# Closing stage of the feed-forward block: partial-sum loads split over two DMA queues, and the final layer norm and residual spread over ScalarE, GpSimd and VectorE

A Trainium2 kernel in raw Bass, reviewed for correctness before it was run.

## The reference

~~~python
import numpy as np
import jax
import jax.numpy as jnp
def _softmax(x, axis=-1):
    return jax.nn.softmax(x, axis=axis)
def _gelu(x):
    return jax.nn.gelu(x, approximate=True)
def _silu(x):
    return jax.nn.silu(x)
def _sigmoid(x):
    return jax.nn.sigmoid(x)
def _layernorm(x, axis=-1, eps=1e-05):
    m = jnp.mean(x, axis=axis, keepdims=True)
    v = jnp.var(x, axis=axis, keepdims=True)
    return (x - m) / jnp.sqrt(v + eps)
def _scatter_add(tgt, idx, src, axis=0):
    return tgt.at[idx].add(src)
def _segment_sum(src, seg, n):
    return jax.ops.segment_sum(src, seg, n)
kernel_name = 'mk_sandwich_d1_jaxref_r8_a65bbf'
def setup_inputs(seed: int=0):
    np.random.seed(seed)
    _w = jnp.asarray
    def _L0_attn_setup():
        import math
        import jax, jax.numpy as jnp
        import numpy as np
        D_MODEL = 256
        NUM_HEADS = 16
        D_HEAD = D_MODEL // NUM_HEADS
        THETA = 10000.0
        def _rope_tables(seq_len, d_head):
            idx = jnp.arange(0, d_head, 2, dtype=jnp.float32)
            inv_freq = THETA ** (-idx / d_head)
            angles = jnp.arange(seq_len, dtype=jnp.float32)[:, None] * inv_freq[None, :]
            return (jnp.cos(angles), jnp.sin(angles))
        def _apply_rope(x, cos, sin):
            B, H, S, d = x.shape
            xp = x.reshape(B, H, S, d // 2, 2)
            xe, xo = (xp[..., 0], xp[..., 1])
            rot = jnp.stack([xe * cos - xo * sin, xe * sin + xo * cos], axis=-1)
            return rot.reshape(B, H, S, d)
        key = jax.random.key(seed)
        k_x, k_q, k_k, k_v, k_o = jax.random.split(key, 5)
        std = math.sqrt(2.0 / (D_MODEL + D_MODEL))
        x = jax.random.normal(k_x, (4, 256, D_MODEL), dtype=jnp.float32)
        Wq = jax.random.normal(k_q, (D_MODEL, D_MODEL), dtype=jnp.float32) * std
        Wk = jax.random.normal(k_k, (D_MODEL, D_MODEL), dtype=jnp.float32) * std
        Wv = jax.random.normal(k_v, (D_MODEL, D_MODEL), dtype=jnp.float32) * std
        Wo = jax.random.normal(k_o, (D_MODEL, D_MODEL), dtype=jnp.float32) * std
        return {'x': x, 'Wq': Wq, 'Wk': Wk, 'Wv': Wv, 'Wo': Wo}
    _L0_attn_in = _L0_attn_setup()
    def _L0_ffn_setup():
        import jax, jax.numpy as jnp
        import numpy as np
        B, S, H = (4, 128, 256)
        E, K, I, SI = (16, 4, 176, 704)
        def _silu_mul(gu, inter):
            return jax.nn.silu(gu[:, :inter]) * gu[:, inter:]
        key = jax.random.key(seed)
        ks = jax.random.split(key, 7)
        s = 0.02
        return {'hidden_states': jax.random.normal(ks[0], (B, S, H), jnp.float32), 'gate_w': jax.random.normal(ks[1], (E, H), jnp.float32) * s, 'expert_gate_up': jax.random.normal(ks[2], (E, 2 * I, H), jnp.float32) * s, 'expert_down': jax.random.normal(ks[3], (E, H, I), jnp.float32) * s, 'shared_gate_up': jax.random.normal(ks[4], (2 * SI, H), jnp.float32) * s, 'shared_down': jax.random.normal(ks[5], (H, SI), jnp.float32) * s, 'shared_gate_vec': jax.random.normal(ks[6], (1, H), jnp.float32) * s}
    _L0_ffn_in = _L0_ffn_setup()
    _d = {'L0_attn_x': _L0_attn_in['x'], 'L0_attn_Wq': _L0_attn_in['Wq'], 'L0_attn_Wk': _L0_attn_in['Wk'], 'L0_attn_Wv': _L0_attn_in['Wv'], 'L0_attn_Wo': _L0_attn_in['Wo'], 'L0_ffn_gate_w': _L0_ffn_in['gate_w'], 'L0_ffn_expert_gate_up': _L0_ffn_in['expert_gate_up'], 'L0_ffn_expert_down': _L0_ffn_in['expert_down'], 'L0_ffn_shared_gate_up': _L0_ffn_in['shared_gate_up'], 'L0_ffn_shared_down': _L0_ffn_in['shared_down'], 'L0_ffn_shared_gate_vec': _L0_ffn_in['shared_gate_vec']}
    _x0 = _d['L0_attn_x']
    _d['L0_attn_x'] = jax.random.normal(jax.random.fold_in(jax.random.key(seed), 1), (4, 512, 256), dtype=_x0.dtype)
    del _x0
    return _d
def reference(L0_attn_x, L0_attn_Wq, L0_attn_Wk, L0_attn_Wv, L0_attn_Wo, L0_ffn_gate_w, L0_ffn_expert_gate_up, L0_ffn_expert_down, L0_ffn_shared_gate_up, L0_ffn_shared_down, L0_ffn_shared_gate_vec):
    def _L0_attn_ref(x, Wq, Wk, Wv, Wo):
        import math
        import jax, jax.numpy as jnp
        import numpy as np
        D_MODEL = 256
        NUM_HEADS = 16
        D_HEAD = D_MODEL // NUM_HEADS
        THETA = 10000.0
        def _rope_tables(seq_len, d_head):
            idx = jnp.arange(0, d_head, 2, dtype=jnp.float32)
            inv_freq = THETA ** (-idx / d_head)
            angles = jnp.arange(seq_len, dtype=jnp.float32)[:, None] * inv_freq[None, :]
            return (jnp.cos(angles), jnp.sin(angles))
        def _apply_rope(x, cos, sin):
            B, H, S, d = x.shape
            xp = x.reshape(B, H, S, d // 2, 2)
            xe, xo = (xp[..., 0], xp[..., 1])
            rot = jnp.stack([xe * cos - xo * sin, xe * sin + xo * cos], axis=-1)
            return rot.reshape(B, H, S, d)
        B, S, D = x.shape
        H, dh = (NUM_HEADS, D_HEAD)
        def proj(W):
            y = jnp.einsum('bsi,oi->bso', x, W)
            return y.reshape(B, S, H, dh).transpose(0, 2, 1, 3)
        q, k, v = (proj(Wq), proj(Wk), proj(Wv))
        cos, sin = _rope_tables(S, dh)
        q = _apply_rope(q, cos, sin)
        k = _apply_rope(k, cos, sin)
        scores = jnp.einsum('bhqd,bhkd->bhqk', q.astype(jnp.float32), k.astype(jnp.float32)) / math.sqrt(dh)
        causal = jnp.tril(jnp.ones((S, S), dtype=bool))
        scores = jnp.where(causal, scores, jnp.finfo(jnp.float32).min)
        probs = jax.nn.softmax(scores, axis=-1).astype(v.dtype)
        attn = jnp.einsum('bhqk,bhkd->bhqd', probs, v)
        attn = attn.transpose(0, 2, 1, 3).reshape(B, S, D)
        return jnp.einsum('bsi,oi->bso', attn, Wo)
    def _L0_ffn_ref(hidden_states, gate_w, expert_gate_up, expert_down, shared_gate_up, shared_down, shared_gate_vec):
        import jax, jax.numpy as jnp
        import numpy as np
        B, S, H = (4, 128, 256)
        E, K, I, SI = (16, 4, 176, 704)
        def _silu_mul(gu, inter):
            return jax.nn.silu(gu[:, :inter]) * gu[:, inter:]
        orig_shape = hidden_states.shape
        x = hidden_states.reshape(-1, H)
        router_logits = x @ gate_w.T
        routing_probs = jax.nn.softmax(router_logits.astype(jnp.float32), axis=-1)
        topk_w, topk_idx = jax.lax.top_k(routing_probs, K)
        topk_w = topk_w / topk_w.sum(axis=-1, keepdims=True)
        topk_w = topk_w.astype(x.dtype)
        combine = (jax.nn.one_hot(topk_idx, E, dtype=x.dtype) * topk_w[..., None]).sum(1)
        shared = _silu_mul(x @ shared_gate_up.T, SI) @ shared_down.T
        shared = shared * jax.nn.sigmoid(x @ shared_gate_vec.T)
        def step(acc, ew):
            w_gu, w_d, cw = ew
            h = _silu_mul(x @ w_gu.T, I)
            return (acc + h @ w_d.T * cw[:, None], None)
        acc0 = jnp.zeros_like(x)
        sparse, _ = jax.lax.scan(step, acc0, (expert_gate_up, expert_down, combine.T))
        return (shared + sparse).reshape(orig_shape)
    x = L0_attn_x
    x = x + _layernorm(_L0_attn_ref(_layernorm(x, axis=-1), L0_attn_Wq, L0_attn_Wk, L0_attn_Wv, L0_attn_Wo), axis=-1)
    x = x + _layernorm(_L0_ffn_ref(_layernorm(x, axis=-1), L0_ffn_gate_w, L0_ffn_expert_gate_up, L0_ffn_expert_down, L0_ffn_shared_gate_up, L0_ffn_shared_down, L0_ffn_shared_gate_vec), axis=-1)
    return x
_drawn_inputs = setup_inputs
def setup_inputs(seed=0):
    import zlib
    import numpy as np
    out = dict(_drawn_inputs(seed))
    spreads = {}
    factors = {}
    for name, (base, spread) in spreads.items():
        noise = np.random.default_rng([zlib.crc32(name.encode()), seed]).standard_normal(out[name].shape)
        drawn = base * np.exp(spread * noise) if base else spread * noise
        out[name] = jnp.asarray(drawn.astype(out[name].dtype))
    for name, factor in factors.items():
        out[name] = (out[name] * factor).astype(out[name].dtype)
    return out
~~~

## The kernel before

This version passed the check below.

Parts that the change does not touch are left out, as marked.

~~~python
from contextlib import ExitStack
import concourse.bass as bass
from concourse import mybir
P = 128
B, S, D = 4, 512, 256
H, DH = 16, 16
TB = S // P
NT = B * TB
KT = D // P
E, K, I, SI = 16, 4, 176, 704
EPS = 1e-5
SLOTS = 6
SR = SLOTS * DH
MR = 3
QR = SR + MR
OCT = 8
QUAD = 4
GC = E + 1
GU = 2 * KT * P
SH = -(-SI // P)
LCOLS = KT * 2 * I + D
SCOLS = LCOLS + D
WCOLS = SCOLS + LCOLS
PAGES = (B * S * K - E) // P + E
ORDER_S = [0, B - 1, 1, 2]
XROW = D + E + 1
XIN, YOUT, ACCS = 12, 4, 2
PACE = 2
NEG = -1e30
ALU = mybir.AluOpType
ACT = mybir.ActivationFunctionType
AX = mybir.AxisListType
# ... lines 33 to 35 left out
Q_HI, Q_MID, Q_LOW = slice(0, 3), slice(3, 6, 2), 4
K_HI, K_MID, K_LOW = slice(2, 5), slice(0, 6, 5), 1
SLOT_HI, SLOT_MID = 2, 5
MAXU = [(0, 0, 8, 4), (1, 0, 4, 2), (1, 4, 4, 2)] + [(i, h, 2, 1) for i in (2, 3) for h in range(0, OCT, 2)]
SCU = [(0, 0, 2), (0, 2, 2), (1, 0, 2), (1, 2, 2), (2, 0, 4), (3, 0, 4)]
SC_LAST = [1, 3, 4, 5]
A_USERS = {"max": "D", "mturn": "A", "score": "A", "norm": "D", "turn1": "AD"}
P_USERS = {"turn": "AD", "qk": "D", "v": "A", "stack": "A"}
M_USERS = {"wo": "A", "turn2": "AD", "logit": "A", "lturn": "D"}
P_KINDS = {"xn", "turn", "qk", "v", "rot", "high", "split", "stack"}
M_KINDS = {"wo", "stat", "add", "xn2", "turn2", "logit", "lturn"}
def users_of(item):
    if item[0] == "stack" and item[2] == 3:
        return "D"
    return A_USERS.get(item[0]) or M_USERS.get(item[0]) or P_USERS.get(item[0], "")
def apart(eng):
    eng.nop(nofuse=True)
ORDER = [
# ... lines 54 to 72 left out
AP_ORDER = [
# ... lines 74 to 91 left out
P_ORDER = [
# ... lines 93 to 99 left out
AM_ORDER = [
# ... lines 101 to 134 left out
FREE = {"a": 0, "aA": 1, "aD": 1, "p": 0, "pA": 0, "pD": 0}
A_RING, P_RING = 2, 2
# ... lines 137 to 144 left out
def attention_block(nc, t, x_in, wqkv_in, wo_in, gw_in, rope_in, ids_in):
    with ExitStack() as ctx:
        def sb(name, shape, dt=F32):
            return ctx.enter_context(nc.sbuf_tensor(name, shape, dt))
        def sem(name):
            return ctx.enter_context(nc.semaphore(name))
        a_ps = ctx.enter_context(nc.psum_tensor("a_ps", [P, A_RING, 2, 512], F32))
        a16 = a_ps[:].rearrange("p r b n -> p r (b n)").bitcast(BF16)
        p_ps = ctx.enter_context(nc.psum_tensor("p_ps", [P, P_RING, 512], F32))
        p16 = p_ps[:].bitcast(BF16)
        att_ps = ctx.enter_context(nc.psum_tensor("att_ps", [P, 2, 512], F32))
# ... lines 156 to 164 left out
        QT = sb("QT", [P, 2, H, S], BF16)
        KTt = sb("KTt", [P, 2, H, S], BF16)
        V = sb("V", [P, TB, H, 2 * DH])
# ... lines 168 to 240 left out
        def unit(seg, item):
            ring, n = seg.index[item]
            return (seg.start[ring] + n) % (A_RING if ring == "a" else P_RING)
        def wait_unit(eng, seg, item):
            ring = seg.index[item][0]
            eng.wait_ge(ready[ring], seg.at(ring, item))
        def run(eng, emit):
            for n, seg in enumerate(segments()):
                a = n - 1 if n > 0 else None
# ... lines 250 to 257 left out
        def slots(ap):
            return ap.rearrange("p h (s d) -> p h s d", d=DH)
        def move_stack(eng, copy, sem_used, seg, item, p):
            s, c = item[1:]
            wait_unit(eng, seg, item)
            dst = (QT if c < 2 else KTt)[0:SR, p % 2, (c % 2) * OCT:(c % 2 + 1) * OCT, s * P:(s + 1) * P]
            copy(dst, p16[0:SR, unit(seg, item), :].rearrange("p (h n) -> p h n", h=OCT)).then_inc(sem_used, 1)
        @block.sync
        def _(sp):
# ... lines 267 to 276 left out
            sp.dma_start(t["xs"].rearrange("(n p) d -> p n d", p=P),
                         zeros[:].unsqueeze(1).to_broadcast([P, PAGES, XROW])).then_inc(t["xs_zeroed"], 16)
            sp.dma_start(t["acc"][0][NT * P:, :], zeros[:, 0:D]).then_inc(t["xs_zeroed"], 16)
            for i in range(1, ACCS):
                sp.dma_start(t["acc"][i].rearrange("(n p) d -> p n d", p=P),
# ... lines 282 to 290 left out
            run(sp, emit)
            sp.wait_ge(t["xs_zeroed"], 16 * (ACCS + 1))
        @block.gpsimd
        def _(pool):
            def scales(n):
                c = slice(0, TB) if n == 0 else slice(TB, NT)
                pool.wait_ge(var_ready, n + 1)
                pool.tensor_scalar(rs[:, c], mv[:, c, 1], EPS, None, ALU.add).then_inc(eps_added, 1)
                pool.wait_ge(eps_added, n + 1)
                pool.tensor_tensor(rs[:, c], rs[:, c], power[:, 0:c.stop - c.start], ALU.pow).then_inc(root_ready, 1)
            pool.memset(ident[:], 1.0).then_inc(pool_const, 1)
            pool.memset(causal[:], 0.0).then_inc(pool_const, 1)
# ... lines 303 to 321 left out
            def emit(seg, item, a, p, m):
# ... lines 323 to 343 left out
                elif kind in ("stat", "add"):
                    n = m * 2 + (kind == "add") + 1
                    pool.wait_ge(mvar_ready, n)
                    pool.tensor_scalar(mrs[:], mmv[:, :, 1], EPS, None, ALU.add).then_inc(meps_added, 1)
                    pool.wait_ge(meps_added, n)
                    pool.tensor_tensor(mrs[:], mrs[:], power[:, 0:TB], ALU.pow).then_inc(mroot_ready, 1)
# ... lines 350 to 359 left out
        def _(act):
# ... lines 361 to 363 left out
            def emit(seg, item, a, p, m):
# ... lines 365 to 399 left out
                elif kind == "score":
# ... lines 401 to 405 left out
                    if old >= 0:
                        act.wait_ge(pv_done, (a * QUAD + old // len(SCU)) * TB + SCU[old % len(SCU)][0] + 1)
                    src = a_ps[:, unit(seg, item)]
                    dst = probs[:, (q * len(SCU) + u) % 4, 0:nh * w]
                    if j == 1:
                        src, dst = src[:, :, 0:w], dst.rearrange("p (h n) -> p h n", h=nh)
                    else:
                        src = src.rearrange("p b n -> p (b n)")[:, 0:nh * w]
                    nc.scalar.activation(dst, src, ACT.Exp, scale=float(DH) ** -0.5).then_inc(a_act, 1)
                elif kind == "copy":
                    n = item[1]
# ... lines 417 to 435 left out
        def _(dve):
# ... lines 437 to 452 left out
            dve.wait_ge(root_ready, 1)
            def moments(rows, before):
                for s in range(TB):
                    ins = nc.vector.bn_stats(mstats[:, s, :], rows[:, s, :])
# ... lines 457 to 461 left out
            def emit(seg, item, a, p, m):
                kind = item[0]
                if kind == "xn":
# ... lines 465 to 471 left out
                    nc.vector.tensor_scalar(xn[:, s % 2, :], xr, mean, scale, ALU.subtract,
                                            ALU.mult).then_inc(xn_ready, 1)
                    if a is None and s == 1:
                        dve.wait_ge(w_hi, 1)
# ... lines 476 to 524 left out
                elif kind == "msplit":
                    g = item[1]
                    o = slice(g * OCT, (g + 1) * OCT)
                    base = (a * 2 + g) * 3
                    dve.wait_ge(a_dve, seg.at("aD", ("max", g, len(MAXU) - 1)))
                    nc.vector.tensor_copy(nparts[:, :, g, 0, :], nmax[:, :, o]).then_inc(nparts_step, 1)
                    dve.wait_ge(nparts_step, base + 1)
# ... lines 532 to 538 left out
                elif kind == "norm":
# ... lines 540 to 546 left out
                    nc.vector.tensor_tensor(
                        attn[:, :, n % 2 * QUAD * DH:(n % 2 + 1) * QUAD * DH].rearrange("p s (a d) -> p s a d", a=QUAD),
                        o[:, :, :, 0:DH], rsum[:, n % 2].unsqueeze(3).to_broadcast([P, TB, QUAD, DH]),
                        ALU.mult).then_inc(a_dve, 1)
                elif kind == "turn1":
                    dve.wait_ge(a_act, seg.at("aA", item))
# ... lines 553 to 558 left out
                elif kind == "add":
                    dve.wait_ge(mroot_ready, m * 2 + 1)
                    nc.vector.scalar_tensor_tensor(out=mshift[:], in0=mmv[:, :, 0], scalar=-1.0, in1=mrs[:],
                                                   op0=ALU.mult, op1=ALU.mult).then_inc(mstep, 1)
                    for s in range(TB):
                        row = m * TB + s
# ... lines 565 to 593 left out
        def _(pe):
# ... lines 595 to 609 left out
            def emit(seg, item, a, p, m):
# ... lines 611 to 640 left out
                elif kind == "max":
                    g, u = item[1:]
                    if g == 0 and u == 0:
                        pe.wait_ge(p_act, seg.start["pA"])
                        pe.wait_ge(p_dve, seg.start["pD"])
                        pe.wait_ge(ones_set, 2 if a == 0 else 3)
                        pe.wait_ge(w_lo, 3)
                    r = take(seg, item)
# ... lines 649 to 679 left out
                elif kind == "pv":
                    q, j = item[1:]
                    pe.wait_ge(masked, (a * QUAD + q) * len(SCU) + SC_LAST[j] + 1)
                    if j == 0:
                        if q == 0:
# ... lines 685 to 743 left out
            run(pe, emit)
def products(nc, out, left, right, first, last):
    for i, (l, r) in enumerate(((0, 0), (0, 1), (1, 0))):
        ins = nc.tensor.matmul(out, left[l], right[r], start=first and i == 0, stop=last and i == 2)
    return ins
def ffn_block(nc, t, wsh_in, wex_in, cst_in, cst16_in, out):
    with ExitStack() as ctx:
        def sb(name, shape, dt=F32):
            return ctx.enter_context(nc.sbuf_tensor(name, shape, dt))
        def sem(name):
            return ctx.enter_context(nc.semaphore(name))
        def pb(name, shape):
            return ctx.enter_context(nc.psum_tensor(name, shape, F32))
# ... lines 757 to 783 left out
        ctx.enter_context(nc.sbuf_tensor("w_rest", [P, w_top - nc.sbuf_base], mybir.dt.uint8))
# ... lines 785 to 828 left out
        stats = sb("ystats", [P, 2, TB, 6])
        mv = sb("ymv", [P, 2, TB, 2])
        rs = sb("yrs", [P, 2, TB])
        shift = sb("yshift", [P, 2, TB])
        power = sb("ypower", [P, TB])
        wo_ready = sem("wo_ready")
# ... lines 835 to 876 left out
        order_ready = sem("order_ready")
        xin_in = [sem(f"xin_in{i}") for i in range(XIN)]
        r_turned = sem("r_turned")
        r_xhi = sem("r_xhi")
        r_xlo = sem("r_xlo")
        r_gu = sem("r_gu")
        r_silu = sem("r_silu")
        r_h = sem("r_h")
        r_hturned = sem("r_hturned")
        r_hhi = sem("r_hhi")
        r_hlo = sem("r_hlo")
        r_down = sem("r_down")
        r_y = sem("r_y")
        r_sel = sem("r_sel")
        y_added = [sem(f"y_added{i}") for i in range(ACCS)]
        total_in = [sem(f"total_in{b}") for b in range(B)]
        c_step = sem("c_step")
        y_var = sem("y_var")
        y_eps = sem("y_eps")
        y_root = sem("y_root")
        y_out = sem("y_out")
        out_stored = sem("out_stored")
        EXPERT0 = 6
        PARTS = (slice(0, NT // 2), slice(NT // 2, NT))
        NSTEP = B * SH
        LATE_X = 4
        RANK0, TURN_L, RANK1, TABLE = 2, 5, 10, 13
        NEXT_X = {LATE_X: 1, 9: 2, 15: 3}
        block = ctx.enter_context(nc.Block())
        @block.sync
        def _(sp):
            def load_stage(i, src, cols):
                sp.dma_start(stage[:, i % 2, 0:cols], src).then_inc(stage_in[i % 2], 16)
            load_stage(0, wsh_in[0], GU + D)
            load_stage(1, wsh_in[1], GU + D)
            sp.dma_start(cst[:], cst_in).then_inc(cst_in_sem, 16)
            sp.dma_start(cst16[:], cst16_in).then_inc(cst_in_sem, 16)
            for i in range(2, SH):
                sp.wait_ge(slo_done, i - 1)
                load_stage(i, wsh_in[i], GU + D)
            def expert(k):
                if k < 2:
                    sp.wait_ge(slo_done, SH - 1 + k)
                else:
                    sp.wait_ge(w_ready, k - 1)
                load_stage(SH + k, wex_in[bass.ds(which[k], 1)].rearrange("o p n -> (o p) n"), SCOLS)
            def store_shared(i):
                sp.wait_ge(y_copied, i + 1)
                b = ORDER_S[i]
                sp.dma_start(acc[0][b * S:(b + 1) * S, :].rearrange("(n p) d -> p n d", p=P),
                             yst[:, i % 2]).then_inc(ysh_stored[i % 2], 16)
            sp.wait_ge(order_ready, 1)
            which = []
            for k in range(0, E, 8):
                which.extend(nc.values_load_multi_w_load_instructions(
                    order_i[0:1, k:k + 8], engines=[mybir.EngineType.SP], min_val=0, max_val=E - 1)[1])
            for k in range(early):
                expert(k)
            for i in range(B - 1):
                store_shared(i)
            expert(early)
            expert(early + 1)
            store_shared(B - 1)
            for i in range(PACE):
                sp.wait_ge(scattered[i], 16 * (NT * K // PACE))
            sp.wait_ge(x2_turned, B)
            for q in range(PAGES):
                if q >= XIN:
                    sp.wait_ge(y_added[(q - XIN) % ACCS], 16 * ((q - XIN) // ACCS + 1))
                sp.dma_start(xin[:, q % XIN, :], xs[q * P:(q + 1) * P, :]).then_inc(xin_in[q % XIN], 16)
                k = early + 2 + (q - 6) // 2
                if q >= 6 and q % 2 == 0 and k < E:
                    expert(k)
            for i in range(ACCS):
                sp.wait_ge(y_added[i], 16 * len(range(i, PAGES, ACCS)))
            sp.wait_ge(r_y, PAGES)
            for b in range(B):
                rows = slice(b * S, (b + 1) * S)
                for a in range(ACCS):
                    to = added[:, a - 1] if a else total
                    sp.dma_start(to[:, b * TB:(b + 1) * TB, :], acc[a][rows, :].rearrange("(n p) d -> p n d", p=P)
                                 ).then_inc(total_in[b], 16)
            for b in range(B):
                sp.wait_ge(y_out, b + 1)
                sp.dma_start(out[:, b * TB:(b + 1) * TB, :], total[:, b * TB:(b + 1) * TB, :]).then_inc(out_stored, 16)
            sp.wait_ge(out_stored, 16 * B)
        @block.gpsimd
        def _(pool):
            pool.memset(count[:], 0.0).then_inc(const_set, 1)
            pool.memset(power[:], -0.5).then_inc(const_set, 1)
            pool.memset(h[:], 0.0).then_inc(h_zeroed, 1)
            pool.wait_ge(const_set, 2)
            def shared_low(i):
                pool.wait_ge(shi_done, i + 1)
                pool.tensor_tensor(sw_lo[:, i, :], stage[:, i % 2, 0:GU + D], sw_hi[:, i, :].bitcast(F32),
                                   ALU.subtract).then_inc(slo_done, 1)
            def root(n, var_sem, var, eps_sem, root_sem, to):
                pool.wait_ge(var_sem, n + 1)
                pool.tensor_scalar(to, var, EPS, None, ALU.add).then_inc(eps_sem, 1)
                pool.wait_ge(eps_sem, n + 1)
                pool.tensor_tensor(to, to, power[:], ALU.pow).then_inc(root_sem, 1)
            shared_low(0)
            root(0, fm_var, mmv[:, :, 1], fm_eps, fm_root, mrs[:])
            shared_low(1)
            root(1, fm_var, mmv[:, :, 1], fm_eps, fm_root, mrs[:])
            for i in range(2, SH):
                shared_low(i)
            pool.wait_ge(t["xs_zeroed"], 16 * (ACCS + 1))
            for part in range(2):
                pool.wait_ge(idx_ready, part + 1)
                if part:
                    pool.wait_ge(fm_normed, 1)
                for i in range(PARTS[part].start, PARTS[part].stop):
                    for k in range(K):
                        n = i * K + k
                        if k == 0:
                            pool.wait_ge(down_done, 4 + i)
                        pool.indirect_dma_start(
                            out=xs[:, :], out_offset=bass.IndirectOffsetOnAxis(ap=idx[:, i, k:k + 1], axis=0),
                            in_=xrow[:, i, :], in_offset=None, bounds_check=PAGES * P - 1,
                            oob_is_err=False).then_inc(scattered[n % PACE], 16)
            for i in range(2):
                pool.wait_ge(ysh_stored[i], 16 * (B // 2))
            for p in range(PAGES):
                a = p % ACCS
                pool.wait_ge(r_y, p + 1)
                if p >= ACCS:
                    pool.wait_ge(y_added[a], 16 * (p // ACCS))
                pool.indirect_dma_start(
                    out=acc[a][:, :], out_offset=bass.IndirectOffsetOnAxis(
                        ap=xin[:, p % XIN, XROW - 1:XROW].bitcast(mybir.dt.uint32), axis=0),
                    in_=yout[:, p % YOUT, :], in_offset=None, bounds_check=(NT + 1) * P - 1,
                    oob_is_err=True, compute_op=ALU.add).then_inc(y_added[a], 16)
            for b in range(B):
                root(b, y_var, mv[:, b % 2, :, 1], y_eps, y_root, rs[:, b % 2])
        @block.scalar
        def _(act):
            def exponentials(part):
                o = PARTS[part]
                act.wait_ge(centred, part + 1)
                nc.scalar.activation(eprob[:, o, E:GC], logit[:, o, E:GC], ACT.Exp, scale=-1.0).then_inc(exp_ready, 1)
                nc.scalar.activation(eprob[:, o, 0:E], eprob[:, o, 0:E], ACT.Exp).then_inc(exp_ready, 1)
            def shared_high(i):
                act.wait_ge(stage_in[i % 2], 16 * (i // 2 + 1))
                nc.scalar.copy(sw_hi[:, i, :], stage[:, i % 2, 0:GU + D]).then_inc(shi_done, 1)
            def expert_high(k):
                n = SH + k
                act.wait_ge(stage_in[n % 2], 16 * (n // 2 + 1))
                nc.scalar.copy(w_all[:, E - 1 - k, 0:SCOLS], stage[:, n % 2, :]).then_inc(ehi_done, 1)
            def x2_high(i):
                act.wait_ge(x2_turned, i + 1)
                if i >= 2:
                    act.wait_ge(up_ready, (i - 1) * SH)
                nc.scalar.copy(x2T_hi[:, i % 2], m_ps[:]).then_inc(x2_hi, 1)
            act.wait_ge(wo_ready, 1)
            nc.scalar.copy(mix[:], y_ps[:]).then_inc(mix_copied, 1)
            x2_high(0)
# ... lines 1034 to 1040 left out
            for n in range(NSTEP):
# ... lines 1042 to 1054 left out
                if n % SH == SH - 1:
                    i = n // SH
                    act.wait_ge(down_done, n + 1)
                    if i >= 2:
                        act.wait_ge(ysh_stored[i % 2], 16 * (i // 2))
                    act.wait_ge(sig_ready, 1 + (i in (1, 3)) if i < 2 else 2)
                    for s in range(TB):
                        row = ORDER_S[i] * TB + s
                        ins = nc.scalar.activation(yst[:, i % 2, s, :], y_ps[:, s, :], ACT.Copy,
                                                   scale=comb[:, row, E:GC])
                    ins.then_inc(y_copied, 1)
                if 0 <= n - EXPERT0 < early:
                    expert_high(n - EXPERT0)
            act.wait_ge(down_done, NSTEP)
            for i in range(2):
                act.wait_ge(ysh_stored[i], 16 * (B // 2))
            for p in range(-2, PAGES + 2):
                if 0 <= p < PAGES:
                    act.wait_ge(r_gu, p + 1)
                    if p >= 2:
                        act.wait_ge(r_h, p - 1)
                    nc.scalar.activation(rsilu[:, p % 2, :], gate_ps[:, p % 2, 0:I], ACT.Silu).then_inc(r_silu, 1)
                q = p + 2
                if q < PAGES:
                    act.wait_ge(r_turned, q + 1)
                    if q >= 2:
                        act.wait_ge(r_gu, q - 1)
                    nc.scalar.copy(xT_hi[:, q % 2], m_ps[:, q % 2, 0:D].rearrange("p (k n) -> p k n", k=KT)
                                   ).then_inc(r_xhi, 1)
                q = p - 1
                if 0 <= q < PAGES:
                    act.wait_ge(r_hturned, q + 1)
                    if q >= 2:
                        act.wait_ge(r_down, q - 1)
                    nc.scalar.copy(hT_hi[:, q % 2], up_ps[:, q % 2, 0:D].rearrange("p (k n) -> p k n", k=2)
                                   ).then_inc(r_hhi, 1)
                q = p - 2
                if 0 <= q < PAGES:
                    act.wait_ge(r_down, q + 1)
                    act.wait_ge(r_sel, q // 2 + 1)
                    if q >= YOUT:
                        act.wait_ge(y_added[q % ACCS], 16 * ((q - YOUT) // ACCS + 1))
                    nc.scalar.activation(yout[:, q % YOUT, :], y_ps[:, q % 2 * 2, :], ACT.Copy,
                                         scale=wsel[:, q // 2 % 4, q % 2:q % 2 + 1]).then_inc(r_y, 1)
                if p >= 0 and p % 2 == 0 and early + p // 2 < E:
                    expert_high(early + p // 2)
        @block.vector
        def _(dve):
            links = 0
            def link(ins):
                nonlocal links
                links += 1
                ins.then_inc(step_done, 1)
                dve.wait_ge(step_done, links)
            z = E // 2
            def route(part):
                o = PARTS[part]
                wide = [P, o.stop - o.start, E]
                def over(ap):
                    return ap.unsqueeze(2).to_broadcast(wide)
                link(nc.vector.tensor_reduce(big[:, 0, o], logit[:, o, 0:E], AX.X, ALU.max))
                nc.vector.tensor_tensor(eprob[:, o, 0:E], logit[:, o, 0:E], over(big[:, 0, o]),
                                        ALU.subtract).then_inc(centred, 1)
                yield
                dve.wait_ge(exp_ready, 2 * part + 2)
                nc.vector.tensor_reduce(big[:, 1, o], eprob[:, o, 0:E], AX.X, ALU.add)
                link(nc.vector.tensor_scalar(crest[:, o, E], eprob[:, o, E], 1.0, None, ALU.add))
                nc.vector.reciprocal(big[:, 2, o], big[:, 1, o])
                nc.vector.reciprocal(comb[:, o, E], crest[:, o, E]).then_inc(sig_ready, 1)
                dve.wait_ge(sig_ready, part + 1)
                link(nc.vector.tensor_tensor(prob[:, o], eprob[:, o, 0:E], over(big[:, 2, o]), ALU.mult))
                for i in range(o.start, o.stop):
                    ins = nc.vector.max(top[:, i, :], prob[:, i, :])
# ... lines 1128 to 1141 left out
                link(nc.vector.scalar_tensor_tensor(out=same[:, o], in0=crest[:, o, 0:E], scalar=K + 0.5,
                                                    in1=same[:, o], op0=ALU.is_lt, op1=ALU.mult))
                link(nc.vector.tensor_tensor(more[:, o], more[:, o], same[:, o], ALU.add))
                nc.vector.tensor_copy(mask16[:, o], more[:, o]).then_inc(mask_ready, 1)
                yield
            def combination(part):
                o = PARTS[part]
                wide = [P, o.stop - o.start, E]
                def over(ap):
                    return ap.unsqueeze(2).to_broadcast(wide)
                link(nc.vector.tensor_tensor(crest[:, o, 0:E], more[:, o], prob[:, o], ALU.mult))
                link(nc.vector.tensor_reduce(big[:, 0, o], crest[:, o, 0:E], AX.X, ALU.add))
                link(nc.vector.reciprocal(big[:, 1, o], big[:, 0, o]))
                link(nc.vector.tensor_tensor(xrow[:, o, D:D + E], crest[:, o, 0:E], over(big[:, 1, o]), ALU.mult))
                yield
            def filled(part):
# ... lines 1158 to 1162 left out
            def earlier():
# ... lines 1164 to 1167 left out
                link(nc.vector.tensor_tensor(cmp[:], of_j, of_i, ALU.is_equal))
                link(nc.vector.tensor_tensor(cmp[:], cmp[:], lower, ALU.mult))
                link(nc.vector.tensor_tensor(before[:], before[:], cmp[:], ALU.add))
            def ahead(to, counts):
                link(nc.vector.tensor_tensor(cmp[:], before[:], counts.unsqueeze(1).to_broadcast([P, E, E]), ALU.mult))
                link(nc.vector.tensor_reduce(to, cmp[:], AX.X, ALU.add))
            def chosen_slots(part):
                o = PARTS[part]
                for i in range(o.start, o.stop):
                    ins = nc.vector.max(top[:, i, :], key[:, i, :])
                link(ins)
                nc.vector.tensor_scalar(idx[:, o, :], top[:, o, 0:K], -1.0, None, ALU.add).then_inc(idx_ready, 1)
            rank0 = m_ps[:, 0, 0:(NT // 2 + 1) * E].rearrange("p (n e) -> p n e", e=E)
            rank1 = m_ps[:, 1, 0:(NT // 2 + 1) * E].rearrange("p (n e) -> p n e", e=E)
            def first_slots():
# ... lines 1183 to 1206 left out
                link(nc.vector.tensor_reduce(order[:], cmp[:], AX.X, ALU.add))
                nc.vector.tensor_scalar(order_i[:], order[0:1, :], -1.0, None, ALU.add).then_inc(order_ready, 1)
                yield
            def last_slots():
# ... lines 1211 to 1254 left out
            def after_attention():
                def moments(rows, n):
                    for s in range(TB):
                        ins = nc.vector.bn_stats(mstats[:, s, :], rows[:, s, :])
# ... lines 1259 to 1267 left out
                nc.vector.scalar_tensor_tensor(out=mshift[:], in0=mmv[:, :, 0], scalar=-1.0, in1=mrs[:],
                                               op0=ALU.mult, op1=ALU.mult).then_inc(fm_step, 1)
                for s in range(TB):
                    row = last_rows.start + s
# ... lines 1272 to 1302 left out
            def hidden(n):
                dve.wait_ge(silu_done, n + 1)
                dve.wait_ge(up_ready, n + 1)
                nc.vector.tensor_tensor(hid[:, n % 2, :], silu[:, n % 2, :], up_ps[:, n % 2, :],
                                        ALU.mult).then_inc(hid_done, 1)
            mixing, routing, routing_last = after_attention(), route(0), route(1)
            slots0, slots1, tabling = first_slots(), last_slots(), table()
# ... lines 1310 to 1336 left out
            def select(m):
                pages_of = range(2 * m, min(2 * m + 2, PAGES))
                n = len(pages_of)
                for q in pages_of:
                    dve.wait_ge(xin_in[q % XIN], 16 * (q // XIN + 1))
# ... lines 1342 to 1344 left out
                link(nc.vector.tensor_tensor(picked[:, m % 2, 0:n], xin[:, at:at + n, D:D + E],
                                             onehot[:, 2 * m:2 * m + n, :], ALU.mult))
                nc.vector.tensor_reduce(wsel[:, m % 4, 0:n], picked[:, m % 2, 0:n], AX.X, ALU.add).then_inc(r_sel, 1)
            for p in range(-2, PAGES + 1):
                if 0 <= p < PAGES:
                    dve.wait_ge(r_silu, p + 1)
                    if p >= 2:
                        dve.wait_ge(r_hturned, p - 1)
                    else:
                        dve.wait_ge(h_zeroed, 1)
                    nc.vector.tensor_tensor(h[:, p % 2, 0:I], rsilu[:, p % 2, :], gate_ps[:, p % 2, I:2 * I], ALU.mult)
                    nc.vector.tensor_tensor(h[:, p % 2, P + 64:I + 64], rsilu[:, p % 2, P:I],
                                            gate_ps[:, p % 2, I + P:2 * I], ALU.mult).then_inc(r_h, 1)
                q = p + 2
                if q < PAGES:
                    dve.wait_ge(r_xhi, q + 1)
                    nc.vector.tensor_tensor(xT_lo[:, q % 2], m_ps[:, q % 2, 0:D].rearrange("p (k n) -> p k n", k=KT),
                                            xT_hi[:, q % 2].bitcast(F32), ALU.subtract).then_inc(r_xlo, 1)
                q = p - 1
                if 0 <= q < PAGES:
                    dve.wait_ge(r_hhi, q + 1)
                    nc.vector.tensor_tensor(hT_lo[:, q % 2], up_ps[:, q % 2, 0:D].rearrange("p (k n) -> p k n", k=2),
                                            hT_hi[:, q % 2].bitcast(F32), ALU.subtract).then_inc(r_hlo, 1)
                if p >= 0 and p % 2 == 0 and p < PAGES:
                    select(p // 2)
                if p >= 0 and p % 2 == 0 and early + p // 2 < E:
                    expert_low(early + p // 2)
            def gathered(b):
                rows = slice(b * TB, (b + 1) * TB)
                dve.wait_ge(total_in[b], 16 * ACCS)
                for a in range(ACCS - 1):
                    link(nc.vector.tensor_tensor(total[:, rows, :], total[:, rows, :], added[:, a, rows, :], ALU.add))
                for s in range(TB):
                    ins = nc.vector.bn_stats(stats[:, b % 2, s, :], total[:, b * TB + s, :])
                link(ins)
                for s in range(TB):
                    ins = nc.vector.bn_aggr(mv[:, b % 2, s, :], stats[:, b % 2, s, :])
                ins.then_inc(y_var, 1)
            def finish(b):
                tiles = [(s, b * TB + s) for s in range(TB)]
                m = b % 2
                dve.wait_ge(y_root, b + 1)
                link(nc.vector.scalar_tensor_tensor(out=shift[:, m], in0=mv[:, m, :, 0], scalar=-1.0, in1=rs[:, m],
                                                    op0=ALU.mult, op1=ALU.mult))
                for s, i in tiles:
                    ins = nc.vector.scalar_tensor_tensor(out=total[:, i, :], in0=total[:, i, :],
                                                         scalar=rs[:, m, s:s + 1], in1=x_all[:, i, :],
                                                         op0=ALU.mult, op1=ALU.add)
                link(ins)
                for s, i in tiles:
                    ins = nc.vector.tensor_scalar(total[:, i, :], total[:, i, :], shift[:, m, s:s + 1], None, ALU.add)
                ins.then_inc(y_out, 1)
            gathered(0)
            for b in range(B):
                if b + 1 < B:
                    gathered(b + 1)
                finish(b)
        @block.tensor
        def _(pe):
            for s in range(TB):
                cols = slice(s * P, (s + 1) * P)
                for k in range(KT):
                    ins = products(nc, y_ps[:, s, :], (t["attT_hi"][:, k, cols], t["attT_lo"][:, k, cols]),
                                   (t["wo_hi"][:, k, :], t["wo_lo"][:, k, :]), k == 0, k == KT - 1)
            ins.then_inc(wo_ready, 1)
            def turn_x2(i):
                b = ORDER_S[i]
                for s in range(TB):
                    for k in range(KT):
                        ins = nc.tensor.transpose(m_ps[:, k, s * P:(s + 1) * P],
                                                  xrow[:, b * TB + s, k * P:(k + 1) * P], ident[:])
                ins.then_inc(x2_turned, 1)
            turn_x2(0)
            def gate_up(n):
                i, j = n // SH, n % SH
                if j == 0:
                    pe.wait_ge(x2_lo, i + 1)
                if i == 0:
                    pe.wait_ge(slo_done, j + 1)
                for half, ps in ((0, gate_ps), (1, up_ps)):
                    for c in range(KT):
                        cols = slice((half * KT + c) * P, (half * KT + c + 1) * P)
                        ins = products(nc, ps[:, n % 2, :], (sw_hi[:, j, cols], sw_lo[:, j, cols]),
                                       (x2T_hi[:, i % 2, c, :], x2T_lo[:, i % 2, c, :]), c == 0, c == KT - 1)
                    ins.then_inc(up_ready if half else gate_ready, 1)
            def ranks(part):
                o = PARTS[part]
                n = o.stop - o.start
                pe.wait_ge(mask_ready, part + 1)
                pe.wait_ge(cst_in_sem, 32)
                to = m_ps[:, part, 0:(n + 1) * E]
                nc.tensor.matmul(to[:, 0:n * E], cst16[:, 0, :], mask16[:, o, :].rearrange("p n e -> p (n e)"),
                                 start=True, stop=False, skip_group_check=True)
                for i in range(n):
                    ins = nc.tensor.matmul(to[:, (i + 1) * E:(n + 1) * E].rearrange("p (n e) -> p n e", e=E),
                                           cst16[:, 1, :],
                                           mask16[:, o.start + i, :].unsqueeze(1).to_broadcast([P, n - i, E]),
# ... lines 1442 to 1444 left out
            for n in range(NSTEP):
                i, j = n // SH, n % SH
                if n in NEXT_X:
                    if n == LATE_X:
                        pe.wait_ge(fm_normed, 1)
                        pe.wait_ge(rank_read, 1)
                        pe.wait_ge(x2_lo, 1)
                    else:
                        pe.wait_ge(logit_ready, 1)
                        pe.wait_ge(x2_lo, NEXT_X[n])
# ... lines 1455 to 1483 left out
                if j == 0:
                    if i == 0:
                        pe.wait_ge(mix_copied, 1)
                    else:
                        pe.wait_ge(y_copied, i)
                for s in range(TB):
# ... lines 1490 to 1546 left out
def build(nc, x, wqkv, wo, gw, rope, ids, wsh, wex, cst, cst16, out):
    with ExitStack() as ctx:
        def sb(name, shape, dt=F32):
            return ctx.enter_context(nc.sbuf_tensor(name, shape, dt))
# ... lines 1551 to 1556 left out
        t["xs"] = nc.dram_tensor("xs_dram", (PAGES * P, XROW), F32, kind="Internal").ap()
        t["acc"] = [nc.dram_tensor(f"acc{i}_dram", ((NT + 1) * P, D), F32, kind="Internal").ap() for i in range(ACCS)]
        t["xs_zeroed"] = ctx.enter_context(nc.semaphore("xs_zeroed"))
        attention_block(nc, t, x, wqkv, wo, gw, rope, ids)
        ffn_block(nc, t, wsh, wex, cst, cst16, out)
def kernel(L0_attn_x, L0_attn_Wq, L0_attn_Wk, L0_attn_Wv, L0_attn_Wo, L0_ffn_gate_w, L0_ffn_expert_gate_up,
# ... lines 1563 to 1609 left out
    for name, a in (("x", x), ("wqkv", wqkv), ("wo", wo), ("gw", gw), ("rope", rope), ("ids", ids), ("wsh", wsh), ("wex", wex),
                    ("cst", cst), ("cst16", cst16)):
        arrays[f"in_{name}_dram"] = a
        args[name] = nc.dram_tensor(f"in_{name}_dram", a.shape, mybir.dt.from_np(a.dtype), kind="ExternalInput").ap()
    out = nc.dram_tensor("out_dram", (P, NT, D), F32, kind="ExternalOutput").ap()
# ... lines 1615 to 1619 left out
~~~

## The change

The tail of the kernel loads the two accumulator copies from DRAM, sums them, normalises each batch and adds the residual. The change takes work off VectorE. The loads are issued from both the SP and the ACT queue, ScalarE applies the norm's scale and shift as one `ACT.Identity` activation, and GpSimd adds the residual for the first three batches. VectorE keeps the sum and the moments, and adds the last batch's residual itself because it is idle by then.

~~~diff
--- before.py
+++ after.py
@@ -894,16 +894,24 @@
         y_var = sem("y_var")
         y_eps = sem("y_eps")
         y_root = sem("y_root")
         y_out = sem("y_out")
+        y_shift = sem("y_shift")
+        y_scaled = sem("y_scaled")
         out_stored = sem("out_stored")
         EXPERT0 = 6
         PARTS = (slice(0, NT // 2), slice(NT // 2, NT))
         NSTEP = B * SH
         LATE_X = 4
         RANK0, TURN_L, RANK1, TABLE = 2, 5, 10, 13
         NEXT_X = {LATE_X: 1, 9: 2, 15: 3}
         block = ctx.enter_context(nc.Block())
+        def load_sums(eng, b, which):
+            rows = slice(b * S, (b + 1) * S)
+            for a in which:
+                to = added[:, a - 1] if a else total
+                eng.dma_start(to[:, b * TB:(b + 1) * TB, :], acc[a][rows, :].rearrange("(n p) d -> p n d", p=P)
+                              ).then_inc(total_in[b], 16)
         @block.sync
         def _(sp):
             def load_stage(i, src, cols):
                 sp.dma_start(stage[:, i % 2, 0:cols], src).then_inc(stage_in[i % 2], 16)
@@ -950,13 +958,9 @@
             for i in range(ACCS):
                 sp.wait_ge(y_added[i], 16 * len(range(i, PAGES, ACCS)))
             sp.wait_ge(r_y, PAGES)
             for b in range(B):
-                rows = slice(b * S, (b + 1) * S)
-                for a in range(ACCS):
-                    to = added[:, a - 1] if a else total
-                    sp.dma_start(to[:, b * TB:(b + 1) * TB, :], acc[a][rows, :].rearrange("(n p) d -> p n d", p=P)
-                                 ).then_inc(total_in[b], 16)
+                load_sums(sp, b, range(0, ACCS, 2))
             for b in range(B):
                 sp.wait_ge(y_out, b + 1)
                 sp.dma_start(out[:, b * TB:(b + 1) * TB, :], total[:, b * TB:(b + 1) * TB, :]).then_inc(out_stored, 16)
             sp.wait_ge(out_stored, 16 * B)
@@ -1006,10 +1010,16 @@
                     out=acc[a][:, :], out_offset=bass.IndirectOffsetOnAxis(
                         ap=xin[:, p % XIN, XROW - 1:XROW].bitcast(mybir.dt.uint32), axis=0),
                     in_=yout[:, p % YOUT, :], in_offset=None, bounds_check=(NT + 1) * P - 1,
                     oob_is_err=True, compute_op=ALU.add).then_inc(y_added[a], 16)
+            def residual(b):
+                pool.wait_ge(y_scaled, b + 1)
+                rows = slice(b * TB, (b + 1) * TB)
+                pool.tensor_tensor(total[:, rows, :], total[:, rows, :], x_all[:, rows, :], ALU.add).then_inc(y_out, 1)
             for b in range(B):
                 root(b, y_var, mv[:, b % 2, :, 1], y_eps, y_root, rs[:, b % 2])
+                if b:
+                    residual(b - 1)
         @block.scalar
         def _(act):
             def exponentials(part):
                 o = PARTS[part]
@@ -1097,8 +1107,19 @@
                     nc.scalar.activation(yout[:, q % YOUT, :], y_ps[:, q % 2 * 2, :], ACT.Copy,
                                          scale=wsel[:, q // 2 % 4, q % 2:q % 2 + 1]).then_inc(r_y, 1)
                 if p >= 0 and p % 2 == 0 and early + p // 2 < E:
                     expert_high(early + p // 2)
+            for i in range(ACCS):
+                act.wait_ge(y_added[i], 16 * len(range(i, PAGES, ACCS)))
+            for b in range(B):
+                load_sums(act, b, range(1, ACCS, 2))
+            for b in range(B):
+                act.wait_ge(y_shift, b + 1)
+                for s in range(TB):
+                    i = b * TB + s
+                    ins = nc.scalar.activation(total[:, i, :], total[:, i, :], ACT.Identity,
+                                               bias=shift[:, b % 2, s:s + 1], scale=rs[:, b % 2, s:s + 1])
+                ins.then_inc(y_scaled, 1)
         @block.vector
         def _(dve):
             links = 0
             def link(ins):
@@ -1371,8 +1392,10 @@
                     expert_low(early + p // 2)
             def gathered(b):
                 rows = slice(b * TB, (b + 1) * TB)
                 dve.wait_ge(total_in[b], 16 * ACCS)
+                if b >= 2:
+                    dve.wait_ge(y_scaled, b - 1)
                 for a in range(ACCS - 1):
                     link(nc.vector.tensor_tensor(total[:, rows, :], total[:, rows, :], added[:, a, rows, :], ALU.add))
                 for s in range(TB):
                     ins = nc.vector.bn_stats(stats[:, b % 2, s, :], total[:, b * TB + s, :])
@@ -1380,26 +1403,20 @@
                 for s in range(TB):
                     ins = nc.vector.bn_aggr(mv[:, b % 2, s, :], stats[:, b % 2, s, :])
                 ins.then_inc(y_var, 1)
             def finish(b):
-                tiles = [(s, b * TB + s) for s in range(TB)]
                 m = b % 2
                 dve.wait_ge(y_root, b + 1)
-                link(nc.vector.scalar_tensor_tensor(out=shift[:, m], in0=mv[:, m, :, 0], scalar=-1.0, in1=rs[:, m],
-                                                    op0=ALU.mult, op1=ALU.mult))
-                for s, i in tiles:
-                    ins = nc.vector.scalar_tensor_tensor(out=total[:, i, :], in0=total[:, i, :],
-                                                         scalar=rs[:, m, s:s + 1], in1=x_all[:, i, :],
-                                                         op0=ALU.mult, op1=ALU.add)
-                link(ins)
-                for s, i in tiles:
-                    ins = nc.vector.tensor_scalar(total[:, i, :], total[:, i, :], shift[:, m, s:s + 1], None, ALU.add)
-                ins.then_inc(y_out, 1)
+                nc.vector.scalar_tensor_tensor(out=shift[:, m], in0=mv[:, m, :, 0], scalar=-1.0, in1=rs[:, m],
+                                               op0=ALU.mult, op1=ALU.mult).then_inc(y_shift, 1)
             gathered(0)
             for b in range(B):
                 if b + 1 < B:
                     gathered(b + 1)
                 finish(b)
+            last = slice((B - 1) * TB, NT)
+            dve.wait_ge(y_scaled, B)
+            nc.vector.tensor_tensor(total[:, last, :], total[:, last, :], x_all[:, last, :], ALU.add).then_inc(y_out, 1)
         @block.tensor
         def _(pe):
             for s in range(TB):
                 cols = slice(s * P, (s + 1) * P)
~~~

## The check

The check is the build for the chip, then a run in the instruction-level simulator with its race detector on. The run must end, and the outputs must be finite and agree with the reference within bounds. The ways it can end:

A. it passes
B. a data race: two accesses to the same memory (SBUF, PSUM or DRAM) that nothing orders, a PSUM bank conflict among them
C. a semaphore race: a wait that different increments can meet, or an increment or clear that is not ordered with a wait and can change what the wait sees
D. deadlock or hang: instructions wait on each other for ever, whether the build finds the cycle, the simulator stops, or the run times out
E. NaN or inf turns up in an output or on the way
F. wrong values: finite, but they differ from the reference by more than the check allows
G. a read of memory that was never written or still holds another tile's data, or an access out of bounds
H. the build refuses the kernel: no space, an operand or instruction that the hardware rules do not allow, or a check of the builder such as low-precision accumulation
I. the chip stops the program with an error

## The review, before the run

**Loads.** SP issues `range(0, ACCS, 2)` and ACT issues `range(1, ACCS, 2)`, one DMA each per batch. `total_in[b]` therefore gets 16 + 16 = 32, and VectorE waits for `16 * ACCS` = 32, the full total. Arrival order does not matter.

ACT does not repeat SP's `r_y` wait. It does wait for the final counts of both `y_added` semaphores, and GpSimd issues every scatter only after `pool.wait_ge(r_y, p + 1)`. All page work therefore precedes the loads. Safe.

**`total`, batch b.** VectorE sums and reads it under `link`. ACT rewrites it after `y_shift` reaches b+1. GpSimd (b < 3) or VectorE (b = 3) adds `x_all` after `y_scaled` reaches b+1. Each handoff into these writers is ordered.

**`mv`, `rs`, `shift` (two slots).** `gathered(b)` for b ≥ 2 waits for `y_scaled` ≥ b-1, so ACT has finished batch b-2. That protects `shift` and `rs`. VectorE's unlinked read of `mv` in `finish(b-2)` also precedes that `y_scaled` increment, through `y_shift`. `root(b)` follows `y_var`, so its write of `rs` is covered too. Safe.

**Deadlock.** VectorE runs g0, g1, f0, g2, f1, g3, f2, f3 (`gathered`, `finish`). g2 needs `y_scaled` 1, which follows f0; g3 needs 2, which follows f1. GpSimd runs root 0, root 1, residual 0, root 2, residual 1, root 3, residual 2. Every wait names something already issued. No cycle.

**Numerics and operands.** total·rs + shift + x is the old result apart from rounding order. Identity with [P,1] scale and bias is an ordinary activation. The GpSimd add touches only SBUF. Safe.

**`y_out`, the least trusted place.** Before, VectorE made all four increments in batch order. Now GpSimd makes three, in `residual(0)` to `residual(2)`, and VectorE makes the fourth after `dve.wait_ge(y_scaled, B)`. SP still reads the count as a batch number: `sp.wait_ge(y_out, b + 1)`, then it stores batch b.

That needs VectorE's increment to come last, so `residual(2)` must precede it. Tracing back from VectorE's last add:
- `y_scaled` 4 needs `y_shift` 4.
- `y_shift` 4 comes from `finish(3)`, which needs `y_root` 4.
- `y_root` 4 comes from GpSimd's `root(3)`.

In the GpSimd loop `root(3)` comes before `residual(2)`: `root(b, ...)` runs first, then `residual(b - 1)`. Residuals 0 and 1 are therefore behind the chain, but `residual(2)` is not. VectorE waits on nothing that `residual(2)` produces.

So `y_out` can go 1, 2 (GpSimd), 3 (VectorE), 4 (GpSimd). SP's wait for 3 can then pass on VectorE's increment, and SP stores batch 2 while GpSimd has yet to add its residual. Waits 1, 2 and 4 are sound.

Timing does not close this. Both paths start from `y_scaled` 3. GpSimd adds 1024 fp32 elements at about 2.6 cycles each, roughly 2.2 µs. ACT needs four 256-element activations, about 1.6 µs or more, and then VectorE needs about 1.2 µs for 1024 elements. The finishes lie within about a microsecond of each other. GpSimd probably wins in simulation, so values may even come out right. Order by luck is still what a semaphore race check reports: one wait value, two unordered increments from different engines.

If VectorE did win, the same fault would also be a data race on `total[:, 8:12, :]`, between the store's read and GpSimd's write. A separate semaphore for the last batch, or a VectorE wait for `y_out` ≥ B-1 before its add, would order it.

Chances: A 9%, B 11%, C 73%, D 2%, E 0.5%, F 2%, G 1%, H 1%, I 0.5%.

Forecast: C.

## The result

The version failed with a semaphore race.

~~~text
SemaphoreRace: SP (I-4921) waits for semaphore $225 y_out >= 3, which can be met by Pool (I-5579) (incremented it to 3) and also by DVE (I-8164) (incremented it to 4): on hardware the wait may pass after either.
~~~

## The repair

A later version passed the same check. Against the failing version:

~~~diff
--- before.py
+++ after.py
@@ -889,18 +889,19 @@
         r_y = sem("r_y")
         r_sel = sem("r_sel")
         y_added = [sem(f"y_added{i}") for i in range(ACCS)]
         total_in = [sem(f"total_in{b}") for b in range(B)]
         c_step = sem("c_step")
         y_var = sem("y_var")
         y_eps = sem("y_eps")
         y_root = sem("y_root")
         y_out = sem("y_out")
+        y_last = sem("y_last")
         y_shift = sem("y_shift")
         y_scaled = sem("y_scaled")
         out_stored = sem("out_stored")
         EXPERT0 = 6
         PARTS = (slice(0, NT // 2), slice(NT // 2, NT))
         NSTEP = B * SH
         LATE_X = 4
         RANK0, TURN_L, RANK1, TABLE = 2, 5, 10, 13
         NEXT_X = {LATE_X: 1, 9: 2, 15: 3}
@@ -955,19 +956,22 @@
                 k = early + 2 + (q - 6) // 2
                 if q >= 6 and q % 2 == 0 and k < E:
                     expert(k)
             for i in range(ACCS):
                 sp.wait_ge(y_added[i], 16 * len(range(i, PAGES, ACCS)))
             sp.wait_ge(r_y, PAGES)
             for b in range(B):
                 load_sums(sp, b, range(0, ACCS, 2))
             for b in range(B):
-                sp.wait_ge(y_out, b + 1)
+                if b == B - 1:
+                    sp.wait_ge(y_last, 1)
+                else:
+                    sp.wait_ge(y_out, b + 1)
                 sp.dma_start(out[:, b * TB:(b + 1) * TB, :], total[:, b * TB:(b + 1) * TB, :]).then_inc(out_stored, 16)
             sp.wait_ge(out_stored, 16 * B)
         @block.gpsimd
         def _(pool):
             pool.memset(count[:], 0.0).then_inc(const_set, 1)
             pool.memset(power[:], -0.5).then_inc(const_set, 1)
             pool.memset(h[:], 0.0).then_inc(h_zeroed, 1)
             pool.wait_ge(const_set, 2)
             def shared_low(i):
@@ -1409,19 +1413,19 @@
                 nc.vector.scalar_tensor_tensor(out=shift[:, m], in0=mv[:, m, :, 0], scalar=-1.0, in1=rs[:, m],
                                                op0=ALU.mult, op1=ALU.mult).then_inc(y_shift, 1)
             gathered(0)
             for b in range(B):
                 if b + 1 < B:
                     gathered(b + 1)
                 finish(b)
             last = slice((B - 1) * TB, NT)
             dve.wait_ge(y_scaled, B)
-            nc.vector.tensor_tensor(total[:, last, :], total[:, last, :], x_all[:, last, :], ALU.add).then_inc(y_out, 1)
+            nc.vector.tensor_tensor(total[:, last, :], total[:, last, :], x_all[:, last, :], ALU.add).then_inc(y_last, 1)
         @block.tensor
         def _(pe):
             for s in range(TB):
                 cols = slice(s * P, (s + 1) * P)
                 for k in range(KT):
                     ins = products(nc, y_ps[:, s, :], (t["attT_hi"][:, k, cols], t["attT_lo"][:, k, cols]),
                                    (t["wo_hi"][:, k, :], t["wo_lo"][:, k, :]), k == 0, k == KT - 1)
             ins.then_inc(wo_ready, 1)
             def turn_x2(i):
~~~

## Which parts matter

Each of these was run through the same check:

- only the part of the repair at lines 898 to 898 (from `y_shift = sem("y_shift")`) of the failing version: failed with a semaphore race, as before
- the repair without its part at lines 964 to 964 (from `sp.wait_ge(y_out, b + 1)`) of the failing version: deadlocked ("DeadlockException: Deadlock detected! / simulate(): machine quiescent with 5 timeline(s) still parked — deadlock: /   core 0 I-14585: parked on SemWait { wait: SyncWait { sync_type: semaphore, id: 97, ant_name: Some("barrier_Pool_Activation_PE_DVE_SP_release"), wait_mode: sem_ge_imm, wait_value: Some(1), wait_reg: None }, receive_overhead_ns: 4 }")
- the repair without its part at lines 1418 to 1418 (from `nc.vector.tensor_tensor(total[:, last, :], total[:, last, :], x_all[:,`) of the failing version: failed with a semaphore race, as before

## Why

**The fault.** `y_out` is one counter with two writers that nothing orders at its third step. GpSimd increments it in `residual(b)`, through `ALU.add).then_inc(y_out, 1)`. Its loop calls `residual(b - 1)` for b = 1, 2, 3, so it makes three increments, for batches 0, 1 and 2. VectorE makes the fourth with the add on `total[:, last, :]`. SP reads the count as a batch number: `sp.wait_ge(y_out, b + 1)`, then the store of batch b.

**Why the third wait is open.** VectorE's last add waits for `y_scaled` to reach `B`. That needs the fourth `y_shift`, which comes from `finish(3)`, which needs the fourth `y_root`, which comes from `root(3)`.

In the GpSimd loop's trip b = 3, `root(b, ...)` comes first and `residual(b - 1)`, here `residual(2)`, comes after it. `residual(0)` and `residual(1)` come before `root(3)` in that engine's code, so VectorE's increment is behind both. Nothing on VectorE's path waits for `residual(2)`.

The increments to 1 and 2 are therefore always GpSimd's. The next two may come in either order.

**How this matches the message.** The tool names SP waiting for `y_out >= 3`, Pool having made it 3 and DVE having made it 4. GpSimd's three increments are in its own order and VectorE's was fourth, so Pool's increment to 3 is `residual(2)`. GpSimd won in this run. The checker objects because VectorE's increment could equally have been the third.

**The repair.** VectorE's add now increments a new semaphore, `y_last`, and SP waits for `y_last` to reach 1 before it stores batch 3. `y_out` is left with one writer whose increments follow batch order, so count b + 1 again means that batch b is done. This is a cure: each store now waits for the add that finishes its own batch.

**What the part runs decide.**
- The declaration of `y_last` alone leaves the race. It only supplies the name.
- Without the VectorE line the race stays, because VectorE still increments `y_out`. This is the line that removes it.
- Without the SP part the run deadlocks. In code order, SP's fourth `sp.wait_ge(y_out, b + 1)` comes in the sync block and VectorE's last add in the later vector block. SP waits for 4. That add now counts on `y_last`, so GpSimd's three increments are all that arrive. The printed text names only a barrier wait among five parked timelines; that SP is stuck on `y_out` follows from this count.

The SP part and the VectorE line are therefore needed together.

**What the repair left alone.** The split of the loads in `load_sums`, the `ACT.Identity` activations, `y_shift`, and the wait on `y_scaled` in `gathered` are unchanged in the version that passed.

**What the evidence does not settle.** No run shows VectorE incrementing third, so no output with a wrong batch 2 was seen. An alternative, a wait on VectorE for `y_out` to reach `B - 1` before its last add, would also order the two increments by the same reasoning (not run).

## On a chip

It could do harm: if VectorE's add finished before `residual(2)`, SP could start storing `total[:, 8:12, :]` before GpSimd had finished adding `x_all`, and batch 2 could reach `out` without all of its residual and with no error raised. This rests on the code, and on the Trainium skill's page "Trainium Architecture — The Big Picture", which says that the engines run in parallel and synchronise only through semaphores. How often VectorE would win on a chip is not shown; GpSimd won in the simulator.

## The review in hindsight

The review named the semaphore, the wait value and the two writers that the tool reported. The step that decided it was tracing back from VectorE's add to `root(3)` and then noticing that "In the GpSimd loop `root(3)` comes before `residual(2)`". That separated the sound counts 1 and 2 from the open count 3. It also foresaw that GpSimd would probably win and that the checker would object all the same.

There is one small flaw in the timing paragraph: "Both paths start from `y_scaled` 3." Both paths also depend on `root(3)`: GpSimd runs it before `residual(2)`, and ACT's last batch waits for it through `finish(3)`. If `root(3)` finished later than `y_scaled` 3, GpSimd would have a head start over ACT that the estimate leaves out. The forecast did not rest on this estimate, since the review said that timing does not close the question.

## What to carry to other kernels

When work is moved so that a second engine increments a semaphore whose count is read as an index, check every wait value: unless it needs all the increments that may meet it, each of them must be ordered against the others by code, not by expected timing. Trace back from each engine's increment to the last thing it waits for on the other engine, and see which of the other engine's increments come after that point. Here, giving each writer its own semaphore removed the ambiguity, but the waiter had to move with the increment: moving only the increment deadlocked.
